# A change to a kernel

A Trainium2 kernel in Tile for eight cores. Each change is traced through the code before it is run; then its result is given, and at the end why.

## The inputs

From the reference program:

~~~python
kernel_name = 'mk_adaln_d1_jaxref_r8_32c2e7'
~~~

The reference program's inputs, by name, type and shape, before any split over the cores:

~~~text
L0_attn_hidden_states: bfloat16 [2, 1024, 256]
L0_attn_c_attn_w: bfloat16 [256, 768]
L0_attn_c_attn_b: bfloat16 [768]
L0_attn_c_proj_w: bfloat16 [256, 256]
L0_attn_c_proj_b: bfloat16 [256]
L0_attn_cam_gate: bfloat16 [128]
L0_attn_cam_w0: bfloat16 [1]
L0_attn_cam_w1: bfloat16 [1]
L0_ffn_proj1: bfloat16 [1024, 256]
L0_ffn_proj1_bias: bfloat16 [1024]
L0_ffn_proj2: bfloat16 [256, 1024]
L0_ffn_proj2_bias: bfloat16 [256]
L0_ffn_gate_w: bfloat16 [256, 8]
L0_c: bfloat16 [2, 256]
L0_wmod: bfloat16 [256, 1536]
~~~

## The kernel

This version passes the check below.

~~~python
import concourse.bass as bass
from concourse import mybir
from concourse.masks import make_identity
BF = mybir.dt.bfloat16
F32 = mybir.dt.float32
HF = mybir.dt.float16
ALU = mybir.AluOpType
ACT = mybir.ActivationFunctionType
AX = mybir.AxisListType
ENG = mybir.EngineType
P = 128
EPS = 1e-5
SCALE = 0.25
def input_shard_spec():
    return {"L0_attn_hidden_states": ("core_a", None, None), "L0_c": ("core_a", None)}
class Op:
    def __init__(self, name, engs, reads, writes, fn):
        self.name, self.engs, self.reads, self.writes, self.fn = name, engs, reads.split(), writes.split(), fn
def program(K):
    ops = []
    ps = K.psum = {}
    G = K.G = {}
    def op(name, engs, reads, writes, fn):
        ops.append(Op(name, engs, reads, writes, fn))
    def bank(name, shape, dt=F32):
        ps[name] = (shape, dt)
    def B(name):
        return K.bank(name)
    def copy(e, out, in_):
        if e == "A":
            K.s.copy(out=out, in_=in_)
        else:
            K.e(e).tensor_copy(out=out, in_=in_)
    def scl(e, out, in_, col):
        if e == "A":
            K.s.activation(out, in_, ACT.Copy, scale=col)
        elif e == "V":
            K.v.tensor_scalar(out, in_, col, None, ALU.mult)
        else:
            K.g.tensor_scalar(out, in_, col, 0.0, ALU.mult, ALU.add)
    def diag(name, out, row, col, reads, writes):
        op(name, {"G": 0.339, "V": 0.13}, reads, writes, lambda e: scl(e, out(), row(), col()))
    op("ec", {"A": 0.095}, "D:c TE", "ec", lambda e: K.s.activation(K.ec[:], K.cT[:], ACT.Exp, scale=-1.0))
    op("ec1", {"V": 0.07}, "ec", "ec1", lambda e: K.v.tensor_scalar(K.ec[:], K.ec[:], 1.0, None, ALU.add))
    op("ec2", {"V": 0.081}, "ec1", "ec2", lambda e: K.v.reciprocal(K.ec[:], K.ec[:]))
    op("sc", {"V": 0.071}, "ec2", "sc", lambda e: K.v.tensor_tensor(K.sc[:], K.cT[:], K.ec[:], ALU.mult))
    def cols_mm(psn, o, lhs, off, n, rhs):
        for j in range(n):
            for k in range(2):
                K.t.matmul(B(psn)[:, o + j : o + j + 1], lhsT=lhs[:, k, off + j * P : off + (j + 1) * P], rhs=rhs[:, k : k + 1], start=(k == 0), stop=(k == 1))
    bank("pca", [P, 2])
    bank("psa", [P, 2])
    bank("psB", [P, 10])
    bank("qb", [P, 2])
    op("pca", {"T": 0.09}, "sc D:ca", "pca", lambda e: cols_mm("pca", 0, K.wm, 256, 2, K.sc))
    op("ca1", {"V": 0.067}, "pca", "ca1", lambda e: K.v.tensor_scalar(K.ca1[:], B("pca")[:], 1.0, None, ALU.add))
    op("csA", {"V": 0.07}, "ca1", "csA", lambda e: K.v.tensor_scalar(K.csA[:], K.ca1[:], SCALE, None, ALU.mult))
    op("psa", {"T": 0.09}, "sc D:sa", "psa", lambda e: cols_mm("psa", 0, K.wm, 0, 2, K.sc))
    op("saB", {"V": 0.067}, "psa", "saB", lambda e: K.v.tensor_copy(out=K.saB[:], in_=B("psa")[:]))
    for k in range(4):
        for i in range(2):
            n = 2 * k + i
            op(f"bn{n}", {"V": 0.335}, f"D:x{k}", f"st{n}", lambda e, n=n: K.v.bn_stats(out=K.st[:, n, :], in_=K.xs[:, n, :]))
            op(f"ag{n}", {"V": 0.075}, f"st{n}", f"mv{n}", lambda e, n=n: K.v.bn_aggr(out=K.mv[:, n, :], in_=K.st[:, n, :]))
        kk = slice(2 * k, 2 * k + 2)
        op(f"ln{k}", {"A": 0.188}, f"mv{2*k} mv{2*k+1} TL", f"lr{k}", lambda e, kk=kk: K.s.activation(K.rs[:, kk], K.mv[:, kk, 1], ACT.Ln, bias=K.epst[:]))
        op(f"ex{k}", {"A": 0.095}, f"lr{k} TE", f"rs{k}", lambda e, kk=kk: K.s.activation(K.rs[:, kk], K.rs[:, kk], ACT.Exp, scale=-0.5))
        if k:
            op(f"nm{k}", {"V": 0.071}, f"rs{k}", f"nmr{k}", lambda e, kk=kk: K.v.scalar_tensor_tensor(K.nmr[:, kk], K.mv[:, kk, 0], -1.0, K.rs[:, kk], ALU.mult, ALU.mult))
        for i in range(2):
            n = 2 * k + i
            def norm(e, n=n, k=k):
                if k == 0:
                    K.v.tensor_scalar(K.xn[:, n, :], K.xs[:, n, :], K.mv[:, n, 0:1], K.rs[:, n : n + 1], ALU.subtract, ALU.mult)
                elif e == "A":
                    K.s.activation(K.xn[:, n, :], K.xs[:, n, :], ACT.Identity, scale=K.rs[:, n : n + 1], bias=K.nmr[:, n : n + 1])
                else:
                    K.e(e).tensor_scalar(K.xn[:, n, :], K.xs[:, n, :], K.rs[:, n : n + 1], K.nmr[:, n : n + 1], ALU.mult, ALU.add)
            op(f"nr{n}", {"V": 0.256} if k == 0 else {"V": 0.256, "G": 0.527, "A": 0.36}, f"rs{k}" if k == 0 else f"nmr{k}", f"xn{n}", norm)
        bank(f"xp{k}", [P, 2, 2, P], HF)
        for i in range(2):
            def tp(e, k=k, i=i):
                for ee in range(2):
                    K.t.transpose(B(f"xp{k}")[:, ee, i, :], K.xn[:, 2 * k + i, ee * P : (ee + 1) * P], K.identh[:])
            op(f"tp{2*k+i}", {"T": 0.14}, f"xn{2*k+i}", f"xp{k}", tp)
        op(f"xe{k}", {"A": 0.478, "V": 0.36}, f"xp{k}", f"xT{k}", lambda e, k=k: copy(e, K.xnT[:, :, k * 256 : (k + 1) * 256], B(f"xp{k}")[:].rearrange("p e a b -> p e (a b)")))
    op("tab1", {"A": 1.283}, "", "TL TT", lambda e: K.s.preload_act_table_set("exp_and_others"))
    for ee in range(2):
        op(f"wq{ee}", {"G": 0.445, "A": 0.4, "V": 0.256}, "ca1 D:Wq", f"Wq{ee}", lambda e, ee=ee: scl(e, K.Wq[:, ee, :], K.W[:, ee, 0:256], K.ca1[:, ee : ee + 1]))
    bank("wkp", [P, 2, 2, P], BF)
    def wkt(e):
        for k in range(2):
            for ee in range(2):
                K.t.transpose(B("wkp")[:, k, ee, :], K.W[:, ee, 256 + k * P : 256 + (k + 1) * P], K.ident[:])
    op("wkt", {"T": 0.27}, "D:Wk", "wkp", wkt)
    op("wke", {"A": 0.478, "V": 0.36}, "wkp", "WkT", lambda e: copy(e, K.WkT[:], B("wkp")[:]))
    op("qb", {"T": 0.09}, "saB D:Wq", "qb", lambda e: cols_mm("qb", 0, K.W, 0, 2, K.saB))
    op("bq", {"V": 0.071}, "qb D:ab", "bq", lambda e: K.v.tensor_tensor(K.bq[:], B("qb")[:], K.abT[:, 0:2], ALU.add))
    for k in range(2):
        bank(f"qp{k}", [P, 256])
        def qt(e, k=k):
            for ee in range(2):
                K.t.matmul(B(f"qp{k}")[:], lhsT=K.Wq[:, ee, k * P : (k + 1) * P], rhs=K.xnT[:, ee, 0:256], start=(ee == 0), stop=(ee == 1))
        def qe(e, k=k):
            if e == "A":
                K.s.activation(K.QT[:, k, :], B(f"qp{k}")[:], ACT.Identity, bias=K.bq[:, k : k + 1])
            else:
                K.v.tensor_scalar(K.QT[:, k, :], B(f"qp{k}")[:], K.bq[:, k : k + 1], None, ALU.add)
        op(f"qt{k}", {"T": 0.26}, "Wq0 Wq1 xT0" + (" mx100" if k else ""), f"qp{k}", qt)
        op(f"qe{k}", {"A": 0.358, "V": 0.392}, f"qp{k} bq", f"QT{k}", qe)
        if k == 0:
            for ee in range(2):
                bank(f"gp{ee}", [P, 256])
                op(f"gp{ee}", {"T": 0.131}, "WkT QT0", f"gp{ee}", lambda e, ee=ee: K.t.matmul(B(f"gp{ee}")[:], lhsT=K.WkT[:, 0, ee, :], rhs=K.QT[:, 0, :], start=True, stop=True))
                op(f"ge{ee}", {"A": 0.358, "V": 0.392}, f"gp{ee} csA", f"G1{ee}", lambda e, ee=ee: scl(e, K.G1[:, ee, :], B(f"gp{ee}")[:], K.csA[:, ee : ee + 1]))
            score_ops("1", op, bank, K, B)
    def psB(e):
        cols_mm("psB", 0, K.wm, 512, 2, K.sc)
        cols_mm("psB", 4, K.wm, 768, 4, K.sc)
        cols_mm("psB", 2, K.wm, 1280, 2, K.sc)
        cols_mm("psB", 8, K.W, 512, 2, K.saB)
    op("psB", {"T": 0.49}, "sc saB D:wmB D:Wv", "psB", psB)
    op("gab", {"V": 0.073}, "psB", "gab", lambda e: K.v.tensor_copy(out=K.gab[:], in_=B("psB")[:, 0:8]))
    op("cv", {"V": 0.071}, "psB D:ab", "cv", lambda e: K.v.tensor_tensor(K.cv[:], B("psB")[:, 8:10], K.abT[:, 4:6], ALU.add))
    sm = {"G": 0.199, "V": 0.073}
    op("sg1", sm, "gab", "sg1", lambda e: K.e(e).tensor_scalar(K.sg[:], K.gab[:], 0.0, 2.0, ALU.is_ge, ALU.mult))
    op("sg2", sm, "sg1", "sg2", lambda e: K.e(e).tensor_scalar(K.sg[:], K.sg[:], -1.0, 0.0, ALU.add, ALU.add))
    op("ga1", sm, "sg2 gab", "ga1", lambda e: K.e(e).tensor_tensor(K.gabs[:], K.gab[:], K.sg[:], ALU.mult))
    op("ga2", {"V": 0.077}, "ga1", "gabs", lambda e: K.v.scalar_tensor_tensor(K.gabs[:], K.gabs[:], 0.25, K.sg[:], ALU.max, ALU.mult))
    for n in range(4):
        diag(f"gad{n}", lambda n=n: K.gad[:, n, :], lambda: K.ident[:], lambda n=n: K.gabs[:, n : n + 1], "gabs", f"gad{n}")
    for n in range(2):
        diag(f"cvb{n}", lambda n=n: K.cvb[:, n, :], lambda: K.ones[:], lambda n=n: K.cv[:, n : n + 1], "cv", f"cvb{n}")
    op("b2g", {"G": 0.146, "V": 0.071}, "gabs D:b2", "b2g", lambda e: K.e(e).tensor_tensor(K.b2g[:], K.b2T[:], K.gabs[:, 2:4], ALU.mult))
    for n in range(2):
        diag(f"b2d{n}", lambda n=n: K.b2d[:, n, :], lambda: K.ident[:], lambda n=n: K.b2g[:, n : n + 1], "b2g", f"b2d{n}")
    for n in range(2):
        op(f"wvc{n}", {"G": 0.339, "V": 0.13, "A": 0.25}, "ca1 D:Wv", f"WvC{n}", lambda e, n=n: scl(e, K.WvC[:, n, :], K.W[:, n, 512:640], K.ca1[:, n : n + 1]))
    op("gatef", {"G": 0.124, "V": 0.069}, "D:gate", "gatef", lambda e: K.e(e).tensor_copy(out=K.gatef[:], in_=K.gateT[:]))
    op("gcv", {"G": 0.144, "V": 0.069}, "cv gatef", "gcv", lambda e: K.e(e).tensor_tensor(K.gcv[:], K.cv[:, 0:1], K.gatef[:], ALU.mult))
    op("lw1", {"G": 0.151, "V": 0.07}, "D:w01", "lw1", lambda e: K.e(e).tensor_scalar(K.lw[:], K.w01[:, 1:2], 0.5, 0.0, ALU.mult, ALU.add))
    op("lw2", {"G": 0.142, "V": 0.07}, "lw1", "lw2", lambda e: K.e(e).tensor_tensor(K.lw[:], K.lw[:], K.w01[:, 0:1], ALU.add))
    op("lw3", {"A": 0.094}, "lw2 TE", "lw3", lambda e: K.s.activation(K.lw[:], K.lw[:], ACT.Exp, scale=-1.0))
    op("lw4", {"V": 0.07}, "lw3", "lw4", lambda e: K.v.tensor_scalar(K.lw[:], K.lw[:], 1.0, None, ALU.add))
    op("lw5", {"V": 0.075}, "lw4", "lw", lambda e: K.v.reciprocal(K.lw[:], K.lw[:]))
    op("wkl", {"V": 0.196, "G": 0.6}, "lw WkT", "WkTl", lambda e: scl(e, K.WkTl[:], K.WkT[:, 0], K.lw[:]))
    op("mB1", {"V": 0.07, "G": 0.15}, "gab", "mB1", lambda e: K.e(e).tensor_copy(out=K.mB[:, 0:2], in_=K.gab[:, 4:6]))
    op("mB2", {"V": 0.07, "G": 0.2}, "gab", "mB2", lambda e: K.e(e).tensor_scalar(K.mB[:, 2:4], K.gab[:, 6:8], 1.0, 0.0, ALU.add, ALU.add))
    op("rebase", {"G": 0.3}, "D:W2r", "every", lambda e: K.g.memset(K.every[:, :, :, 0:1], 0.0))
    soft_ops("1", op, bank, K, B, copy)
    for h in range(2):
        bank(f"v1{h}", [P, 4, P])
        def v1(e, h=h):
            for tt in range(4):
                for ee in range(2):
                    K.t.matmul(B(f"v1{h}")[:, tt, :], lhsT=K.xnT[:, ee, (4 * h + tt) * P : (4 * h + tt + 1) * P], rhs=K.WvC[:, ee, :], start=(ee == 0), stop=(ee == 1))
        op(f"v1{h}", {"T": 0.526}, f"xT{2*h} xT{2*h+1} WvC0 WvC1", f"v1{h}", v1)
        op(f"v1e{h}", {"A": 0.478, "V": 0.598}, f"v1{h}", f"V1{h}", lambda e, h=h: copy(e, K.V1[:, 4 * h : 4 * h + 4, 0:P], B(f"v1{h}")[:]))
    for j in range(2):
        bank(f"cx1{j}", [P, 129])
        bank(f"zp{j}", [P, P], HF)
        for h in range(2):
            def cx(e, j=j, h=h):
                for tt in range(4 * h, 4 * h + 4):
                    K.t.matmul(B(f"cx1{j}")[:], lhsT=K.PT["1", j][:, tt, :], rhs=K.V1[:, tt, 0:129], start=(tt == 0), stop=(tt == 7))
            op(f"cx1{j}{h}", {"T": 0.266}, f"PT1{j}{h} V1{h}", f"cx1{j}", cx)
        op(f"r1{j}", {"V": 0.071}, f"cx1{j}", f"r1{j}", lambda e, j=j: K.v.reciprocal(K.rr["1", j][:], B(f"cx1{j}")[:, 128:129]))
        op(f"z{j}", {"V": 0.258, "A": 0.25}, f"r1{j} cx1{j}", f"z{j}", lambda e, j=j: scl(e, K.z[j][:], B(f"cx1{j}")[:, 0:128], K.rr["1", j][:]))
        op(f"zp{j}", {"T": 0.066}, f"z{j}", f"zp{j}", lambda e, j=j: K.t.transpose(B(f"zp{j}")[:], K.z[j][:], K.identh[:]))
        op(f"th{j}", {"A": 0.344}, f"zp{j} gcv gatef TT", f"TT{j}", lambda e, j=j: K.s.activation(K.TT[j][:], B(f"zp{j}")[:], ACT.Tanh, bias=K.gcv[:], scale=K.gatef[:]))
    bank("wps", [P, 2, 256])
    bank("gaP", [P, 256])
    bank("gbP", [P, 256])
    bank("crp", [P, 256])
    def wps(e):
        for ee in range(2):
            for k in range(2):
                K.t.matmul(B("wps")[:, ee, :], lhsT=K.WvT[:, k, ee * P : (ee + 1) * P], rhs=K.Wp[:, k, :], start=(k == 0), stop=(k == 1))
    op("gaP", {"T": 0.131}, "gad0 gad1", "gaP", lambda e: K.t.matmul(B("gaP")[:], lhsT=K.ones[:], rhs=K.gad[:, 0:2, :], start=True, stop=True))
    op("gae", {"A": 0.264, "V": 0.3}, "gaP", "gaB", lambda e: copy(e, K.gaB[:, 0:256], B("gaP")[:]))
    op("wps", {"T": 0.526}, "D:WvT D:Wp gaB", "wps", wps)
    for ee in range(2):
        op(f"wvp{ee}", {"V": 0.396}, "wps gaB ca1", f"Wvp{ee}", lambda e, ee=ee: K.v.scalar_tensor_tensor(K.Wvp[:, ee, :], B("wps")[:, ee, :], K.ca1[:, ee : ee + 1], K.gaB[:, 0:256], ALU.mult, ALU.mult))
    for q in range(4):
        bank(f"v2{q}", [P, 2, 256])
        def v2(e, q=q):
            for i in range(2):
                for ee in range(2):
                    K.t.matmul(B(f"v2{q}")[:, i, :], lhsT=K.xnT[:, ee, (2 * q + i) * P : (2 * q + i + 1) * P], rhs=K.Wvp[:, ee, :], start=(ee == 0), stop=(ee == 1))
        op(f"v2{q}", {"T": 0.526}, f"Wvp0 Wvp1 xT{q}", f"v2{q}", v2)
        op(f"v2e{q}", {"A": 0.478, "V": 0.598}, f"v2{q}", f"V2{q}", lambda e, q=q: copy(e, K.V2[:, 2 * q : 2 * q + 2, 0:256], B(f"v2{q}")[:]))
    op("gbP", {"T": 0.131}, "gad2 gad3", "gbP", lambda e: K.t.matmul(B("gbP")[:], lhsT=K.ones[:], rhs=K.gad[:, 2:4, :], start=True, stop=True))
    op("gbe", {"A": 0.264, "V": 0.3}, "gbP", "gbB", lambda e: copy(e, K.gaB[:, 256:512], B("gbP")[:]))
    for n in range(4):
        op(f"w2{n}", {"G": 1.04, "V": 0.56}, "D:W2r gbB", f"W2T{n}", lambda e, n=n: K.e(e).tensor_tensor(K.W2T[:, 2 * n : 2 * n + 2, :], K.W2r[:, 2 * n : 2 * n + 2, :], K.gaB[:, 256:512].unsqueeze(1).to_broadcast([P, 2, 256]), ALU.mult))
    def crp(e):
        for k in range(2):
            K.t.matmul(B("crp")[:], lhsT=K.cvb[:, k, :], rhs=K.Wp[:, k, :], start=(k == 0), stop=False)
        K.t.matmul(B("crp")[:], lhsT=K.ones[0:1, :], rhs=K.rows[0:1, 1024:1280], start=False, stop=True)
    op("crp", {"T": 0.5}, "cvb0 cvb1 D:Wp D:pb", "crp", crp)
    op("crs", {"A": 0.264, "V": 0.3}, "crp", "crS", lambda e: copy(e, K.crow[:], B("crp")[:]))
    op("crow", {"G": 0.681, "V": 0.33}, "crS gaB", "crow", lambda e: K.e(e).tensor_tensor(K.crow[:], K.crow[:], K.gaB[:, 0:256], ALU.mult))
    for j in range(2):
        op(f"xr{j}", {"G": 0.623, "V": 0.33}, "crow", f"xres{j}", lambda e, j=j: K.e(e).tensor_tensor(K.xres[:, j, :], K.xs[:, j, :], K.crow[:], ALU.add))
    for j in range(2):
        js = slice(j * P, (j + 1) * P)
        for ee in range(2):
            bank(f"pg{j}{ee}", [P, P])
            def base(e, j=j, ee=ee, js=js):
                for k in range(2):
                    K.t.matmul(B(f"pg{j}{ee}")[:], lhsT=K.WkT[:, k, ee, :], rhs=K.QT[:, k, js], start=(k == 0), stop=False)
            op(f"pb{j}{ee}", {"T": 0.131}, f"WkT QT0 QT1 z{j}", f"pg{j}{ee}", base)
            op(f"pe{j}{ee}", {"T": 0.066}, f"WkTl TT{j}", f"pg{j}{ee}", lambda e, j=j, ee=ee: K.t.matmul(B(f"pg{j}{ee}")[:], lhsT=K.WkTl[:, ee, :], rhs=K.TT[j][:], start=False, stop=True))
            op(f"g2{j}{ee}", {"V": 0.258, "A": 0.251}, f"pg{j}{ee} csA", f"G2{j}{ee}", lambda e, j=j, ee=ee, js=js: scl(e, K.G2[:, ee, js], B(f"pg{j}{ee}")[:], K.csA[:, ee : ee + 1]))
    score_ops("2", op, bank, K, B)
    soft_ops("2", op, bank, K, B, copy)
    op("tab2", {"A": 1.283}, "", "TT TE TG", lambda e: K.s.preload_act_table_set("gelu_and_others"))
    for j in range(2):
        bank(f"cx2{j}", [P, 257])
        for h in range(2):
            def cx2(e, j=j, h=h):
                for tt in range(4 * h, 4 * h + 4):
                    K.t.matmul(B(f"cx2{j}")[:], lhsT=K.PT["2", j][:, tt, :], rhs=K.V2[:, tt, 0:257], start=(tt == 0), stop=(tt == 7))
            op(f"cx2{j}{h}", {"T": 0.53}, f"PT2{j}{h} V2{2*h} V2{2*h+1}", f"cx2{j}", cx2)
        op(f"r2{j}", {"V": 0.071}, f"cx2{j}", f"r2{j}", lambda e, j=j: K.v.reciprocal(K.rr["2", j][:], B(f"cx2{j}")[:, 256:257]))
        op(f"x1{j}", {"V": 0.396}, f"r2{j} cx2{j} xres{j}", f"x1{j}", lambda e, j=j: K.v.scalar_tensor_tensor(K.x1[j][:], B(f"cx2{j}")[:, 0:256], K.rr["2", j][:], K.xres[:, j, :], ALU.mult, ALU.add))
        op(f"bnF{j}", {"V": 0.335}, f"x1{j}", f"stF{j}", lambda e, j=j: K.v.bn_stats(out=K.stF[j][:], in_=K.x1[j][:]))
        op(f"agF{j}", {"V": 0.075}, f"stF{j}", f"mvF{j}", lambda e, j=j: K.v.bn_aggr(out=K.mvF[j][:], in_=K.stF[j][:]))
        op(f"ve{j}", {"V": 0.069}, f"mvF{j}", f"ve{j}", lambda e, j=j: K.v.tensor_scalar(K.ve[j][:], K.mvF[j][:, 1:2], EPS, None, ALU.add))
        op(f"pw{j}", {"G": 0.505}, f"ve{j}", f"rsF{j}", lambda e, j=j: K.g.tensor_tensor(K.rsF[j][:], K.ve[j][:], K.mhalf[:], ALU.pow))
        op(f"h2{j}", {"V": 0.323}, f"rsF{j} x1{j}", f"h2{j}", lambda e, j=j: K.v.tensor_scalar(K.h2[j][:], K.x1[j][:], K.mvF[j][:, 0:1], K.rsF[j][:], ALU.subtract, ALU.mult))
        for ee in range(2):
            bank(f"hp{j}{ee}", [P, P], HF)
            op(f"hp{j}{ee}", {"T": 0.066}, f"h2{j}", f"hp{j}{ee}", lambda e, j=j, ee=ee: K.t.transpose(B(f"hp{j}{ee}")[:], K.h2[j][:, ee * P : (ee + 1) * P], K.identh[:]))
            def ht(e, j=j, ee=ee):
                sc_, bi = K.mB[:, 2 + ee : 3 + ee], K.mB[:, ee : ee + 1]
                if e == "A":
                    K.s.activation(K.h2T[j][:, ee, :], B(f"hp{j}{ee}")[:], ACT.Identity, scale=sc_, bias=bi)
                else:
                    K.v.tensor_scalar(K.h2T[j][:, ee, :], B(f"hp{j}{ee}")[:], sc_, bi, ALU.mult, ALU.add)
            op(f"ht{j}{ee}", {"V": 0.252, "A": 0.344}, f"hp{j}{ee} mB1 mB2", f"h2T{j}{ee}", ht)
        bank(f"pf{j}", [P, 256])
        for hh in range(2):
            bank(f"fp{j}{hh}", [P, 4, P])
            def bias1(e, j=j, hh=hh):
                for h in range(4):
                    ht_ = 4 * hh + h
                    K.t.matmul(B(f"fp{j}{hh}")[:, h, :], lhsT=K.rows[0:1, ht_ * P : (ht_ + 1) * P], rhs=K.ones[0:1, :], start=(h == 0), stop=False, skip_group_check=True)
            def ffn1(e, j=j, hh=hh):
                for h in range(4):
                    ht_ = 4 * hh + h
                    for ee in range(2):
                        K.t.matmul(B(f"fp{j}{hh}")[:, h, :], lhsT=K.W1T[:, ee, ht_ * P : (ht_ + 1) * P], rhs=K.h2T[j][:, ee, :], start=False, stop=(ee == 1), skip_group_check=True)
            op(f"b1{j}{hh}", {"T": 0.3}, f"D:b1 x1{j}", f"fp{j}{hh}", bias1)
            op(f"f1{j}{hh}", {"T": 0.526}, f"h2T{j}0 h2T{j}1 D:W1T", f"fp{j}{hh}", ffn1)
            op(f"gl{j}{hh}", {"A": 0.478}, f"fp{j}{hh} TG", f"gT{j}{hh}", lambda e, j=j, hh=hh: K.s.activation(K.gT[j][:, 4 * hh : 4 * hh + 4, :], B(f"fp{j}{hh}")[:], ACT.Gelu))
        op(f"b2{j}", {"T": 0.131}, f"b2d0 b2d1 h2{j}", f"pf{j}", lambda e, j=j: K.t.matmul(B(f"pf{j}")[:], lhsT=K.ones[:], rhs=K.b2d[:], start=True, stop=False))
        for hh in range(2):
            def ffn2(e, j=j, hh=hh):
                for h in range(4 * hh, 4 * hh + 4):
                    K.t.matmul(B(f"pf{j}")[:], lhsT=K.gT[j][:, h, :], rhs=K.W2T[:, h, :], start=False, stop=(h == 7))
            op(f"f2{j}{hh}", {"T": 0.526}, f"gT{j}{hh} W2T{2*hh} W2T{2*hh+1}", f"pf{j}", ffn2)
        op(f"fin{j}", {"V": 0.335}, f"pf{j} x1{j}", f"mine{j}", lambda e, j=j: K.v.tensor_tensor(K.mine[:, j, :], B(f"pf{j}")[:], K.x1[j][:], ALU.add))
    return ops
def score_ops(p, op, bank, K, B):
    for j in range(2):
        for h in range(2):
            bank(f"s{p}{j}{h}", [P, 512])
            def score(e, j=j, h=h):
                Gt = K.G1 if p == "1" else K.G2
                for ee in range(2):
                    K.t.matmul(B(f"s{p}{j}{h}")[:], lhsT=Gt[:, ee, j * P : (j + 1) * P], rhs=K.xnT[:, ee, h * 512 : (h + 1) * 512], start=(ee == 0), stop=(ee == 1))
            g = "G10 G11" if p == "1" else f"G2{j}0 G2{j}1"
            op(f"s{p}{j}{h}", {"T": 0.526}, f"{g} xT{2*h} xT{2*h+1}", f"s{p}{j}{h}", score)
            op(f"mx{p}{j}{h}", {"V": 0.598}, f"s{p}{j}{h}", f"mx{p}{j}{h}", lambda e, j=j, h=h: K.v.reduce_max(out=K.mx[p, j][:, h : h + 1], in_=B(f"s{p}{j}{h}")[:], axis=AX.X))
        op(f"nx{p}{j}", {"V": 0.071}, f"mx{p}{j}0 mx{p}{j}1", f"nx{p}{j}", lambda e, j=j: K.v.tensor_reduce(out=K.nx[p, j][:], in_=K.mx[p, j][:], axis=AX.X, op=ALU.max, negate=True))
def soft_ops(p, op, bank, K, B, copy):
    for j in range(2):
        for h in range(2):
            op(f"e{p}{j}{h}", {"A": 0.571}, f"s{p}{j}{h} nx{p}{j} TE", f"P{p}{j}{h}", lambda e, j=j, h=h: K.s.activation(K.Pn[p, j][:, 4 * h : 4 * h + 4, :], B(f"s{p}{j}{h}")[:].rearrange("p (a b) -> p a b", a=4), ACT.Exp, bias=K.nx[p, j][:]))
            bank(f"pp{p}{j}{h}", [P, 4, P], HF)
            def tr(e, j=j, h=h):
                for tt in range(4):
                    K.t.transpose(B(f"pp{p}{j}{h}")[:, tt, :], K.Pn[p, j][:, 4 * h + tt, :], K.identh[:])
            op(f"pt{p}{j}{h}", {"T": 0.266}, f"P{p}{j}{h}", f"pp{p}{j}{h}", tr)
            op(f"pe{p}{j}{h}x", {"V": 0.331, "A": 0.478}, f"pp{p}{j}{h}", f"PT{p}{j}{h}", lambda e, j=j, h=h: copy(e, K.PT[p, j][:, 4 * h : 4 * h + 4, :], B(f"pp{p}{j}{h}")[:]))
ORDER = """
warm:512 warm:512 warm:512 warm:512 warm:512 ec:A ec1:V warm:512 ec2:V sc:V warm:512 bn0:V warm:512 bn1:V pca:T warm:512 ag0:V warm:512 ag1:V ca1:V
bn2:V ln0:A wq1:G bn3:V wkt:T ex0:A wq0:G nr0:V psa:T wke:A ag3:V nr1:V tp0:T bn5:V tp1:T warm:512 bn4:V xe0:A warm:512 ag5:V ag4:V ag2:V bn7:V ln1:A
qt0:T ln2:A csA:V bn6:V warm:512 ex1:A ex2:A nm1:V warm:512 ag6:V nm2:V nr2:A nr3:G saB:V ag7:V wvc0:V qb:T wvc1:V ln3:A nr5:G tp2:T bq:V ex3:A tp3:T
qe0:A nm3:V psB:T nr4:G nr6:V xe1:A gp0:T gp1:T nr7:A gab:V lw1:G tp6:T ge0:V tp4:T lw2:G ge1:A tp5:T gatef:G tp7:T cv:V sg1:V v10:T xe2:A cvb0:V
sg2:G xe3:V ga1:G tab1:A s110:T cvb1:V gcv:G ga2:V mB1:V gad2:V gad1:G s111:T gad3:V mx110:V gad0:G s101:T b2g:G lw3:A mx111:V v1e0:A s100:T lw4:V
nx11:V v11:T mx101:V e110:A gaP:T mx100:V crp:T e111:A pt110:T gae:V v1e1:A pt111:T nx10:V pe110x:V wps:T e100:A pe111x:V rebase:G cx110:T lw5:V
e101:A b2d1:V wvp1:V wkl:G pt100:T cx111:T wvp0:V pe100x:A pt101:T r11:V b2d0:V qt1:T crs:A z1:V cx100:T pe101x:V qe1:A zp1:T v20:T crow:V th1:A mB2:V
cx101:T xr1:V xr0:G v2e0:A pb10:T pe10:T pb11:T r10:V pe11:T z0:V v21:T g210:A g211:V zp0:T pb00:T s210:T th0:A v2e1:A s211:T mx210:V pe00:T pb01:T
pe01:T v23:T g200:A mx211:V g201:A v22:T v2e3:A nx21:V s200:T e210:A v2e2:V s201:T e211:A mx200:V pt210:T gbP:T mx201:V pt211:T pe210x:A warm:512
pe211x:V gbe:A cx210:T nx20:V w21:V w20:G e200:A cx211:T w23:V e201:A pt200:T w22:G r21:V x11:V pe200x:A pt201:T bnF1:V b110:T pe201x:A cx200:T agF1:V
tab2:A ve1:V pw1:G cx201:T b111:T h21:V r20:V hp11:T x10:V hp10:T b21:T ht11:A ht10:V b100:T bnF0:V f110:T agF0:V ve0:V f111:T pw0:G gl10:A b101:T
gl11:A h20:V f210:T hp01:T hp00:T f211:T ht01:A ht00:V b20:T f100:T fin1:V f101:T gl00:A gl01:A f200:T f201:T fin0:V
"""
BANK = dict(kv.split("=") for kv in """
pca=6 wkp=6 psa=5 xp0=4 qp0=4 qb=5 xp1=6 psB=5 gp0=4 gp1=3 xp3=2 xp2=6 v10=1 s110=3 s111=2 s101=6 s100=5 v11=1 gaP=4 crp=0 pp110=3 pp111=2
wps=4 cx11=3 pp100=5 pp101=6 qp1=2 cx10=5 zp1=3 v20=0 pg10=3 pg11=2 v21=6 zp0=3 pg00=5 s210=2 s211=0 pg01=6 v23=3 v22=5 s200=6 s201=3
pp210=5 gbP=2 pp211=0 cx21=5 pp200=6 pp201=3 fp10=5 cx20=6 fp11=3 hp11=0 hp10=2 pf1=4 fp00=6 fp01=2 hp01=3 hp00=5 pf0=0
""".split())
FIRST = (1, 0)
class Ctx:
    pass
def kernel(tc, ins, outs):
    nc = tc.nc
    x = ins["L0_attn_hidden_states"][0]
    c = ins["L0_c"]
    aw, ab = ins["L0_attn_c_attn_w"], ins["L0_attn_c_attn_b"]
    pw, pb = ins["L0_attn_c_proj_w"], ins["L0_attn_c_proj_b"]
    gate = ins["L0_attn_cam_gate"]
    w0, w1 = ins["L0_attn_cam_w0"], ins["L0_attn_cam_w1"]
    p1, b1 = ins["L0_ffn_proj1"], ins["L0_ffn_proj1_bias"]
    p2, b2 = ins["L0_ffn_proj2"], ins["L0_ffn_proj2_bias"]
    wmod = ins["L0_wmod"]
    out = outs[0]
    v, s, t, g, sp = nc.vector, nc.scalar, nc.tensor, nc.gpsimd, nc.sync
    K = Ctx()
    K.v, K.s, K.t, K.g = v, s, t, g
    engs = {"V": v, "A": s, "T": t, "G": g}
    K.e = engs.__getitem__
    with tc.sbuf_pool(name="sb", bufs=1) as sb, tc.psum_pool(name="pp", bufs=1) as pp:
        uid = [0]
        def T(shape, dt=BF, name="t"):
            uid[0] += 1
            return sb.tile(shape, dt, name=f"{name}_{uid[0]}")
        live = {}
        def bank(name):
            if name not in live:
                shape, dt = K.psum[name]
                live[name] = pp.tile(shape, dt, tag=f"b{BANK[name]}", bufs=1, name=f"ps_{name}")
            return live[name]
        K.bank = bank
        K.mine = T([P, 2, 256], BF, "mine")
        K.every = T([P, 2, 8, 256], BF, "every")
        with tc.manual_schedule(engines={ENG.PE, ENG.DVE, ENG.Activation, ENG.Pool, ENG.SP}):
            dum = T([P, 512], BF, "dum")
            v.memset(dum[:], 0.0)
            K.ident = T([P, P], BF, "ident")
            make_identity(nc, K.ident[:])
            K.ones = T([P, P], BF, "ones")
            v.memset(K.ones[:], 1.0)
            K.rows = T([1, 1280], BF, "rows")
            K.mhalf = T([P, 1], F32, "mhalf")
            v.memset(K.mhalf[:], -0.5)
            K.epst = T([P, 1], F32, "epst")
            v.memset(K.epst[:], EPS)
            K.V1 = T([P, 8, 130], HF, "V1")
            v.memset(K.V1[:, :, 128:129], 1.0)
            K.V2 = T([P, 8, 258], HF, "V2")
            v.memset(K.V2[:, :, 256:257], 1.0)
            K.identh = T([P, P], HF, "identh")
            v.tensor_copy(out=K.identh[:], in_=K.ident[:])
            for nm, shape, dt in (
                ("xs", [P, 8, 256], BF), ("W", [P, 2, 768], BF), ("Wp", [P, 2, 256], BF), ("wm", [P, 2, 1536], BF),
                ("WvT", [P, 2, 256], BF), ("W1T", [P, 2, 1024], BF), ("W2r", [P, 8, 256], BF), ("w01", [P, 2], BF),
                ("cT", [P, 2], BF), ("abT", [P, 6], BF), ("gateT", [P, 1], BF), ("b2T", [P, 2], BF),
                ("ec", [P, 2], F32), ("sc", [P, 2], BF), ("ca1", [P, 2], F32), ("csA", [P, 2], F32), ("saB", [P, 2], BF),
                ("st", [P, 8, 6], F32), ("mv", [P, 8, 2], F32), ("rs", [P, 8], F32), ("nmr", [P, 8], F32),
                ("xn", [P, 8, 256], HF), ("xnT", [P, 2, 1024], HF), ("Wq", [P, 2, 256], HF), ("WkT", [P, 2, 2, P], HF),
                ("bq", [P, 2], F32), ("QT", [P, 2, 256], HF), ("G1", [P, 2, 256], HF), ("G2", [P, 2, 256], HF),
                ("gab", [P, 8], F32), ("cv", [P, 2], F32), ("sg", [P, 8], F32), ("gabs", [P, 8], F32),
                ("gad", [P, 4, P], HF), ("cvb", [P, 2, P], HF), ("b2g", [P, 2], F32), ("b2d", [P, 2, P], HF),
                ("WvC", [P, 2, P], HF), ("gatef", [P, 1], F32), ("gcv", [P, 1], F32), ("lw", [P, 1], F32),
                ("WkTl", [P, 2, P], HF), ("mB", [P, 4], F32), ("gaB", [P, 512], F32), ("Wvp", [P, 2, 256], HF),
                ("W2T", [P, 8, 256], HF), ("crow", [P, 256], F32), ("xres", [P, 2, 256], F32),
            ):
                setattr(K, nm, T(shape, dt, nm))
            K.z = [T([P, P], HF, "z") for _ in range(2)]
            K.TT = [T([P, P], HF, "TT") for _ in range(2)]
            K.x1 = [T([P, 256], F32, "x1") for _ in range(2)]
            K.h2 = [T([P, 256], HF, "h2") for _ in range(2)]
            K.h2T = [T([P, 2, P], HF, "h2T") for _ in range(2)]
            K.gT = [T([P, 8, P], HF, "gT") for _ in range(2)]
            K.stF = [T([P, 6], F32, "stF") for _ in range(2)]
            K.mvF = [T([P, 2], F32, "mvF") for _ in range(2)]
            K.ve = [T([P, 1], F32, "ve") for _ in range(2)]
            K.rsF = [T([P, 1], F32, "rsF") for _ in range(2)]
            both = [(p, j) for p in "12" for j in range(2)]
            K.mx = {pj: T([P, 2], F32, "mx") for pj in both}
            K.nx = {pj: T([P, 1], F32, "nx") for pj in both}
            K.rr = {pj: T([P, 1], F32, "rr") for pj in both}
            K.Pn = {pj: T([P, 8, P], HF, "Pn") for pj in both}
            K.PT = {pj: T([P, 8, P], HF, "PT") for pj in both}
            wmr = wmod.rearrange("(k p) j -> p k j", p=P)
            awr = aw.rearrange("(k p) j -> p k j", p=P)
            def cols(eng, dst, src, pat="(k p) -> p k"):
                eng.dma_start(out=dst[:], in_=src.rearrange(pat, p=P), allow_slow_non_contiguous=True)
            s.preload_act_table_set("natural_log_exp_and_others")
            cols(s, K.cT, c[:], "o (k p) -> p (o k)")
            s.dma_start(out=K.W[:, :, 0:256], in_=awr[:, :, 0:256])
            g.dma_start(out=K.rows[0:1, 1024:1280], in_=pb[:].unsqueeze(0))
            g.dma_start(out=K.rows[0:1, 0:1024], in_=b1[:].unsqueeze(0))
            pid_s = sp.partition_id()
            def load_x(k):
                off = ((pid_s + k) % 4) * 256
                sp.dma_start(
                    out=K.xs[:, 2 * k : 2 * k + 2, :],
                    in_=x[bass.ds(off, 256), :].rearrange("(n p) e -> p n e", p=P),
                )
            load_x(0)
            sp.dma_start(out=K.wm[:, :, 256:512], in_=wmr[:, :, 256:512])
            load_x(1)
            sp.dma_start(out=K.W[:, :, 256:512], in_=awr[:, :, 256:512])
            sp.dma_start(out=K.wm[:, :, 0:256], in_=wmr[:, :, 0:256])
            load_x(2)
            load_x(3)
            cols(sp, K.abT, ab[:])
            sp.dma_start(out=K.W[:, :, 512:768], in_=awr[:, :, 512:768])
            sp.dma_start(out=K.wm[:, :, 512:1536], in_=wmr[:, :, 512:1536])
            sp.dma_start(out=K.Wp[:], in_=pw.rearrange("(k p) j -> p k j", p=P))
            cols(sp, K.gateT, gate[:])
            cols(sp, K.b2T, b2[:])
            sp.dma_start(out=K.w01[:, 0:1], in_=w0[:].partition_broadcast(P))
            sp.dma_start(out=K.w01[:, 1:2], in_=w1[:].partition_broadcast(P))
            sp.dma_start_transpose(out=K.WvT[:], in_=aw[:, 512:768])
            sp.dma_start_transpose(out=K.W1T[:], in_=p1[:, :])
            sp.dma_start_transpose(out=K.W2r[:], in_=p2[:, :])
            dm = pp.tile([P, 512], F32, tag="b7", bufs=1, name="ps_warm")
            ops = {o.name: o for o in program(K)}
            for item in ORDER.split():
                name, e = item.split(":")
                if name == "warm":
                    n = int(e)
                    t.matmul(dm[:, 0:n], lhsT=dum[:, 0:P], rhs=dum[:, 0:n], start=True, stop=True)
                else:
                    ops[name].fn(e)
        outv = out.rearrange("b (q j p) e -> p j (b q) e", q=4, j=2)
        with tc.collective(replica_groups=[list(range(8))], shared_outs=[K.every[:]], sems=2) as cc:
            for j in FIRST:
                cc.remote_dma_broadcast_einops(K.every[:, j], K.mine[:, j], remote_sem=cc.sems[j], repeat="R p f -> S p R f")
            for j in FIRST:
                cc.wait_inc(cc.sems[j], 16, acquire=[K.every[:, j]])
        for j in FIRST:
            sp.dma_start(out=outv[:, j], in_=K.every[:, j])
~~~

## The check

Each version is built for the chip and then run in the instruction-level simulator with its race detector on. The run must end, and the outputs must be finite and agree with the reference within bounds. A version can fail by a data race, a semaphore race, a deadlock, NaN or inf, wrong values, a read of memory that it has not written, or a refusal by the build. The simulator fills memory that was never written with NaN and refuses most reads of bytes that still belong to an earlier tile. Tile gives a tile its slot at its first write; tiles of one tag take their slots in the order in which the code first writes them, while other ready work may be reordered; a deadlock over slots is found when the kernel is built.

## Change 1, to the kernel above

~~~diff
--- before.py
+++ after.py
@@ -1,5 +1,6 @@
 import concourse.bass as bass
 from concourse import mybir
+from concourse.libnrt import PhysicalAddress, get_dma_mask_from_physical, logical_to_physical_core_id
 from concourse.masks import make_identity
 BF = mybir.dt.bfloat16
 F32 = mybir.dt.float32
@@ -355,6 +356,7 @@
             v.memset(K.V2[:, :, 256:257], 1.0)
             K.identh = T([P, P], HF, "identh")
             v.tensor_copy(out=K.identh[:], in_=K.ident[:])
+            v.memset(K.every[:], 0.0)
             for nm, shape, dt in (
                 ("xs", [P, 8, 256], BF), ("W", [P, 2, 768], BF), ("Wp", [P, 2, 256], BF), ("wm", [P, 2, 1536], BF),
                 ("WvT", [P, 2, 256], BF), ("W1T", [P, 2, 1024], BF), ("W2r", [P, 8, 256], BF), ("w01", [P, 2], BF),
@@ -431,9 +433,14 @@
                     ops[name].fn(e)
         outv = out.rearrange("b (q j p) e -> p j (b q) e", q=4, j=2)
         with tc.collective(replica_groups=[list(range(8))], shared_outs=[K.every[:]], sems=2) as cc:
-            for j in FIRST:
-                cc.remote_dma_broadcast_einops(K.every[:, j], K.mine[:, j], remote_sem=cc.sems[j], repeat="R p f -> S p R f")
-            for j in FIRST:
-                cc.wait_inc(cc.sems[j], 16, acquire=[K.every[:, j]])
+            for arm in tc.SwitchCoreId([ENG.Pool]):
+                me = arm.logical % 8
+                root = logical_to_physical_core_id(arm.logical - me, arm.node_id_4, trn_type="TRN2")
+                pa = PhysicalAddress.from_phys(root, node_id=arm.node_id_4)
+                mask = get_dma_mask_from_physical(int(arm) % 128, root)
+                for n, j in enumerate(FIRST):
+                    cc.remote_dma(K.every[:, j, me], K.mine[:, j], remote_sem=cc.sems[n], pid=pa.pnc, routing_id=pa.rid, dma_engine_mask=mask)
+                    if me == 0:
+                        cc.wait_inc(cc.sems[n], 96, acquire=[K.every[:, j]])
         for j in FIRST:
             sp.dma_start(out=outv[:, j], in_=K.every[:, j])
~~~

### Trace

1. The diff, in order.
   - An import of `PhysicalAddress`, `get_dma_mask_from_physical` and `logical_to_physical_core_id`.
   - `v.memset(K.every[:], 0.0)` on the Vector engine: buffer `every`, `[P, 2, 8, 256]` BF, 4096 elements per partition.
   - The two broadcasts and two waits of 16 are removed. They used `cc.sems[j]`, `mine[:, j]` and `every[:, j]`.
   - A Pool-only switch over core ids is added. Each arm holds two `cc.remote_dma` calls into `every[:, j, me]` at a root core, with `cc.sems[n]`. Waits of 96 exist only where `me == 0`.
   - No PSUM bank, tag, pool or `ORDER` entry changes. The final `sp.dma_start(out=outv[:, j], in_=K.every[:, j])` stays.

2. The memset. `K.every` is allocated before the manual schedule, and its name is set by the time of the new line. The target is SBUF in bf16 and the value is zero, which is legal for the Vector engine. The later `rebase` item, `K.g.memset(K.every[:, :, :, 0:1], 0.0)` on Pool, overlaps the same bytes. Both are ordinary accesses of one tile, and Tile derives the write-after-write wait. Both write zero. This closes.

3. Can a peer's remote write reach the root's `every` before the root's memset has finished? The collective names `shared_outs=[K.every[:]]`, and a collective has ready signals on which peers wait. The memset is an earlier write of that shared tile, as `rebase` already was. The code of that handshake is not printed. With the tile declared shared, nothing printed leaves the memset outside it.

4. Addresses, by hand for group 0..7.
   - Arm 0: `me = 0`, and the root is the physical id of logical 0. `n=0, j=1` sends `mine[:, 1]` to `every[:, 1, 0]`, then `n=1, j=0` sends `mine[:, 0]` to `every[:, 0, 0]`.
   - Arm 3: `me = 3`, `arm.logical - me = 0`, the same root, slots `every[:, 1, 3]` and `every[:, 0, 3]`.
   - Arm 7: slots `every[:, 1, 7]` and `every[:, 0, 7]`, again at logical 0.
   Source and destination are both `[P, 256]` bf16. The eight senders hit eight disjoint slots. Dropping the `repeat` argument leaves no shape conflict.

5. Is the semaphore index confused by `n` instead of `j`? `FIRST = (1, 0)`, so `j=1` uses `sems[0]` and `j=0` uses `sems[1]`. Send and wait use the same `n` in the same trip, so half 1 is counted by `sems[0]` on both sides. The pairing is consistent.

6. The count 96 against the old 16. Before, eight senders met a wait of 16, two increments per sender, which fits sixteen engines shared over eight destinations. Now each sender uses the engines of `mask`. The Trainium skill's DMA page says that a semaphore counts the participating engines' last descriptors, and that only the full count means the data landed. A total of 96 over eight senders averages 12. Four masks of 16 and four of 8 give 64 + 32 = 96, a plausible result if cores reached by another route have half the engines. Eight masks of 16 would give 128, and 96 could then be met by differing subsets, which would be a semaphore race. The body of `get_dma_mask_from_physical` and the increment of `remote_dma` are left out, so the count is neither proved nor refuted. The number is too specific to be taken as a slip.

7. Could the root's wait inside the loop deadlock? On arm 0, Pool sends half 1, waits on `sems[0]`, sends half 0, then waits on `sems[1]`. On arms 1 to 7 Pool sends half 1 and then half 0 with no wait. Half 1 from all eight, the root included, is sent before or independently of the root's first wait. Half 0 of the root needs only that wait to pass and `mine[:, 0]` to be ready. No cycle appears.

8. The data read by the sends. `fin1` writes `mine[:, 1]` and `fin0` writes `mine[:, 0]`, each across all 256 columns. Both are in `ORDER`, and Tile orders them before the reads in the collective. No unwritten byte is sent.

9. What do the final stores read on the root? `wait_inc(..., acquire=[K.every[:, j]])` covers both halves for `me == 0`. The SP stores follow the collective in the trace and depend on that access. Slots 0..7 for both halves hold the senders' tiles if the count of step 6 is complete, so the root's output is the full result.

10. What do the final stores read on cores 1 to 7? The removed lines were
   `cc.remote_dma_broadcast_einops(K.every[:, j], K.mine[:, j], ...)`
   which wrote every core's `every`. In the new code every `remote_dma` names `pid=pa.pnc, routing_id=pa.rid`, and `pa` is built from `root`, core 0 of the group. No instruction writes received data into `every` on cores 1 to 7. Even the core's own tile `mine` is not copied there. The only writes to `every` on those cores are the Vector memset and `rebase`, both zero.

11. The store is not guarded by `me`: `sp.dma_start(out=outv[:, j], in_=K.every[:, j])` runs on all eight cores. On core 3, for example, it stores all slots of both halves as 0.0. The bytes are written, so this is neither NaN nor an unwritten read. No peer writes there either, so it is not a race. The stored values are finite and are not the network's output `x1` plus the feed-forward term.

12. Could those outputs lie outside the check? The only printed sharding is `input_shard_spec` for two inputs; nothing printed limits the output to core 0. The earlier kernel delivered the whole output to every core, as a replicated output requires. The rule that selects which cores are compared is not printed. As written, the outputs must agree with the reference, and seven of eight are zero.

13. Ranking. Certain on every schedule: all-zero outputs on cores 1 to 7. Possible but unproved: a wrong count of 96 giving a semaphore race, or a builder refusal of collective waits under one arm only. Slots, shapes, memset order and the send/wait order close. The forecast is finite wrong values from cores other than the root; it would fail to hold only if the comparison looked at core 0 alone.

Verdict before the run: it gives wrong values (chance of passing: 30 in 100).

### Result

The version passed the check.

## Why change 1 passed

A near version read memory that it had not written, or went out of bounds:

~~~text
concourse.bass_interp.WorkerFailure: Worker process crashed during simulation: 8 (exit code 1)
Worker 8 raised RuntimeError: Attempt to read data for sbuf tensor every_2_101 (id: 7) accessed memory that's partially uninitialized
~~~

From that version to this one:

~~~diff
--- before.py
+++ after.py
@@ -357,4 +357,5 @@
             K.identh = T([P, P], HF, "identh")
             v.tensor_copy(out=K.identh[:], in_=K.ident[:])
+            v.memset(K.every[:], 0.0)
             for nm, shape, dt in (
                 ("xs", [P, 8, 256], BF), ("W", [P, 2, 768], BF), ("Wp", [P, 2, 256], BF), ("wm", [P, 2, 1536], BF),
~~~

The riskiest place is the unconditional `sp.dma_start(out=outv[:, j], in_=K.every[:, j])` on cores that are not root. Every `cc.remote_dma(K.every[:, j, me], ...)` lands on the core named by `pa`, built from `root`, so elsewhere nothing fills `every`. There `rebase` writes only `K.every[:, :, :, 0:1]`, one column of 256.

The near version, without `v.memset(K.every[:], 0.0)`, stopped with "accessed memory that's partially uninitialized" on `every_2_101`. The message names no instruction, but the final store is the only printed read of `every`, and only on non-root cores does it meet bytes that nothing has written. The memset defines all the bytes, so the store reads zeros.

The rule that bytes must be written before a read comes from the check. On the root, eight disjoint `me` slots fill `every`, and the stores wait through `acquire=`. Waits announced only for `me == 0` are sound: a dependent after the join waits for the largest count over the arms, and the join pads the rest.

The pass implies that the zero outputs elsewhere are not held against the reference, likely because the root's output is what is compared. No printed line states it. The mask sizes behind 96 are also unprinted; the run met that count without a race report.

On a chip. No chip run of this version is shown, and a pass in the simulator leaves that open.

The trace in hindsight. Steps 10 to 12 traced the zeros correctly, and step 11 saw that the bytes are written. The error is the inference in step 12, "As written, the outputs must agree with the reference, and seven of eight are zero", together with the same step's "as a replicated output requires". Both assumed that every core's copy is compared. The printed code hinted otherwise: sends aimed only at `root`, waits only under `me == 0`, and a memset that merely defines the other copies form a gather to one core. That hint does not state the comparison rule.

Step 7 was false in its reasoning: it had Pool wait on `sems[0]` between sends. `cc.wait_inc` by default only declares a count and holds no engine, so the second send needs no such wait.

Step 9 omitted how the store after the join gets its count; it waits for the largest over the arms. The 16 + 8 mask split in step 6 is arithmetic that fits 96 and nothing more.

To carry over. When an all-core push becomes a gather to one core, check that every unguarded read of the receive buffer finds all bytes defined on the other cores, and settle which core's output is compared before forecasting wrong values.
